# A change to a kernel

A Trainium2 kernel in Tile. Each change is traced through the code before it is run; then its result is given, and at the end why.

## The inputs

From the reference program:

~~~python
kernel_name = 'mk_adj_preln_d4_adj_512_17d222'
~~~

The reference program's inputs, by name, type and shape:

~~~text
x: float32 [128, 64, 512]
adj: float32 [128, 64, 64]
nodemask: float32 [128, 64]
L0_gnn_Wqk: float32 [512, 1024]
L0_gnn_Wv: float32 [512, 512]
L1_gnn_Wq_w: float32 [512, 512]
L1_gnn_Wq_b: float32 [512]
L1_gnn_Wk_w: float32 [512, 512]
L1_gnn_Wk_b: float32 [512]
L1_gnn_Wv_w: float32 [512, 512]
L1_gnn_Wv_b: float32 [512]
L2_gnn_Wq: float32 [512, 512]
L2_gnn_bq: float32 [512]
L2_gnn_Wk: float32 [512, 512]
L2_gnn_bk: float32 [512]
L2_gnn_Wv: float32 [512, 512]
L2_gnn_bv: float32 [512]
L2_gnn_Wo: float32 [512, 512]
L2_gnn_bo: float32 [512]
L3_gnn_Wv: float32 [512, 512]
L3_gnn_bv: float32 [512]
L3_gnn_aw: float32 [1024, 1]
L3_gnn_ab: float32 [1]
L3_gnn_Wk: float32 [3, 512, 512]
L3_gnn_bk: float32 [3, 512]
~~~

## The kernel

This version passes the check below.

~~~python
from contextlib import ExitStack
import concourse.bass as bass
import concourse.tile as tile
from concourse import mybir
from concourse.masks import make_identity
from concourse._compat import with_exitstack
FP = mybir.dt.float32
AF = mybir.ActivationFunctionType
ALU = mybir.AluOpType
AX = mybir.AxisListType
P = 128
N = 64
D = 512
K = D // P
H = 8
TT = 2
T = TT * P
F = D // 2
EPS = 1e-5
@with_exitstack
def kernel_body(ctx: ExitStack, tc: tile.TileContext, a: dict, out: bass.AP):
    nc = tc.nc
    x_d, adj_d, adjT_d = a["x"], a["adj"], a["adjT"]
    n_tok = x_d.shape[0]
    n_blk = n_tok // T
    const = ctx.enter_context(tc.tile_pool(name="const", bufs=1))
    wpool = ctx.enter_context(tc.tile_pool(name="weights", bufs=1))
    big = ctx.enter_context(tc.tile_pool(name="big", bufs=2))
    med = ctx.enter_context(tc.tile_pool(name="med", bufs=3))
    snap = ctx.enter_context(tc.tile_pool(name="snap", bufs=2))
    small = ctx.enter_context(tc.tile_pool(name="small", bufs=3))
    ps_tr = ctx.enter_context(tc.tile_pool(name="ps_tr", bufs=2, space=bass.MemoryType.PSUM))
    ps_mm = ctx.enter_context(tc.tile_pool(name="ps_mm", bufs=4, space=bass.MemoryType.PSUM))
    ps_sc = ctx.enter_context(tc.tile_pool(name="ps_sc", bufs=2, space=bass.MemoryType.PSUM))
    def tokens(ap):
        return ap.rearrange("(t p) d -> p t d", p=P)
    def rows(b: int):
        return slice(b * T, (b + 1) * T)
    def load_x(b: int, source, stage: int):
        x = big.tile([P, TT, D], FP, tag="x", name=f"x{stage}_{b}", bufs=3)
        nc.sync.dma_start(x, tokens(source))
        return x
    def load_adjT(b: int, stage: int):
        adjT = med.tile([P, TT, N], FP, tag="adjT", name=f"adjT{stage}_{b}")
        nc.sync.dma_start(adjT, tokens(adjT_d[rows(b), :]))
        return adjT
    def load_adjq(b: int):
        adjq = med.tile([P, TT, 2, N], FP, tag="adjq", name=f"adjq_{b}")
        aq = adj_d[rows(b), :].rearrange("(t g q) j -> q t g j", g=2, q=N)
        for g in range(2):
            nc.sync.dma_start(adjq[g * N : (g + 1) * N], aq)
        return adjq
    B11, B21, B22, T1, T2, T4, T3 = range(7)
    quarters = ((B11, T3), (B21, B22))
    def slot(place: int, name: str):
        return wpool.tile([P, 7, 2, F], FP, tag=f"w{place}", name=name)
    def formed(w, engine):
        engine.tensor_tensor(w[:, T1], w[:, T3], w[:, B11], ALU.subtract)
        engine.tensor_tensor(w[:, T2], w[:, B22], w[:, T1], ALU.subtract)
        engine.tensor_tensor(w[:, T4], w[:, B21], w[:, T2], ALU.subtract)
        engine.tensor_tensor(w[:, T3], w[:, B22], w[:, T3], ALU.subtract)
    def fetched(name: str, place: int, queue):
        w = slot(place, name)
        for i in range(2):
            for j in range(2):
                queue.dma_start(
                    w[:, quarters[i][j]],
                    a[name][i * F : (i + 1) * F, j * F : (j + 1) * F].rearrange(
                        "(k p) o -> p k o", p=P
                    ),
                )
        return w
    def weight(name: str, place: int, queue):
        w = fetched(name, place, queue)
        formed(w, nc.gpsimd)
        return w
    def column(name: str):
        c = const.tile([P, K], FP, tag=name, name=name)
        nc.sync.dma_start(c, a[name])
        return c
    def row(name: str):
        r = const.tile([P, D], FP, tag=name, name=name)
        nc.sync.dma_start(r, a[name].to_broadcast([P, D]))
        return r
    def factor(ap, which: str, layer: int, queue):
        w = slot({"q": 4, "k": 5}[which], f"{which}_{layer}")
        w = w.rearrange("p s k o -> p (s k o)")[:, : K * D].rearrange("p (k o) -> p k o", k=K)
        for k in range(K):
            queue.dma_start(w[:, k, :], ap[k * P : (k + 1) * P, :])
        return w
    f0 = [factor(a["L0_Wqk"][:, i * D : (i + 1) * D], c, 0, nc.scalar) for i, c in enumerate("qk")]
    first = load_x(0, x_d[rows(0), :], 0), load_adjT(0, 0)
    mcol = const.tile([P, n_tok // P], FP, tag="mcol", name="mcol")
    nc.sync.dma_start(mcol, a["maskcol"])
    b1q, b1k, b2q, b2k = (column(n) for n in ("L1_bq", "L1_bk", "L2_bq", "L2_bk"))
    w0v = fetched("L0_Wv", 1, nc.sync)
    b1v = row("L1_bv")
    ident = const.tile([P, P], FP, tag="ident", name="ident")
    make_identity(nc, ident)
    ones_bd = const.tile([P, P], FP, tag="ones_bd", name="ones_bd")
    nc.gpsimd.memset(ones_bd, 0.0)
    eye = const.tile([P, N], FP, tag="eye", name="eye")
    for g in range(2):
        h = slice(g * N, (g + 1) * N)
        nc.vector.memset(ones_bd[h, h], 1.0)
        nc.vector.tensor_copy(eye[h, :], ident[h, h])
    neghalf = const.tile([P, TT], FP, tag="neghalf", name="neghalf")
    nc.gpsimd.memset(neghalf, -0.5)
    n_bd = 4
    bds = []
    for i in range(n_bd):
        e = const.tile([P, TT, P], FP, tag=f"bd{i}", name=f"bd{i}")
        nc.gpsimd.memset(e, 0.0)
        bds.append(e)
    turn = [0]
    def next_bd():
        turn[0] += 1
        return bds[turn[0] % n_bd]
    def norm_T(x, name: str):
        stats = small.tile([P, TT, 6], FP, tag="stats", name=f"stats_{name}")
        mv = small.tile([P, TT, 2], FP, tag="mv", name=f"mv_{name}")
        for t in range(TT):
            nc.vector.bn_stats(stats[:, t, :], x[:, t, :])
            nc.vector.bn_aggr(mv[:, t, :], stats[:, t, :])
        ve = small.tile([P, TT], FP, tag="ve", name=f"ve_{name}")
        nc.vector.tensor_scalar(ve, mv[:, :, 1], EPS, None, ALU.add)
        rstd = small.tile([P, TT], FP, tag="rstd", name=f"rstd_{name}")
        nc.gpsimd.tensor_tensor(rstd, ve, neghalf, ALU.pow)
        nmr = small.tile([P, TT], FP, tag="nmr", name=f"nmr_{name}")
        nc.vector.scalar_tensor_tensor(nmr, mv[:, :, 0], -1.0, rstd, ALU.mult, ALU.mult)
        hT = big.tile([P, K, T], FP, tag="hT", name=f"hT_{name}")
        hs = []
        for t in range(TT):
            h = med.tile([P, D], FP, tag="h", name=f"h_{name}_{t}", bufs=6)
            hs.append(h)
            nc.scalar.activation(
                h, x[:, t, :], AF.Relu, bias=nmr[:, t : t + 1], scale=rstd[:, t : t + 1]
            )
            pt = ps_tr.tile([P, K, P], FP, tag="tr", name=f"tr_{name}_{t}")
            for k in range(K):
                nc.tensor.transpose(pt[:, k, :], h[:, k * P : (k + 1) * P], ident)
            ht = hT[:, :, t * P : (t + 1) * P]
            if t % 2:
                nc.scalar.copy(ht, pt)
            else:
                nc.vector.tensor_copy(ht, pt)
        return hs, hT
    def sums(hT, name: str, places=("S", "S")):
        A11, A12, A21, A22 = (
            hT[:, j * 2 : (j + 1) * 2, i * P : (i + 1) * P] for i in range(2) for j in range(2)
        )
        (S1, S2), (S3, S4) = (
            (s[:, 0], s[:, 1])
            for s in (
                med.tile([P, 2, 2, P], FP, tag=tag, name=f"S{i}_{name}", bufs=6 if tag == "S" else 3)
                for i, tag in enumerate(places)
            )
        )
        nc.gpsimd.tensor_tensor(S1, A21, A22, ALU.add)
        nc.gpsimd.tensor_tensor(S2, S1, A11, ALU.subtract)
        nc.gpsimd.tensor_tensor(S4, A12, S2, ALU.subtract)
        nc.gpsimd.tensor_tensor(S3, A11, A21, ALU.subtract)
        return {1: (A11, B11), 4: (A22, T4), 5: (S1, T1), 6: (S2, T2),
                2: (A12, B21), 3: (S4, B22), 7: (S3, T3)}
    class Product:
        def __init__(self, name: str, feature_major: bool = False):
            self.name, self.feature_major = name, feature_major
            ab = ps_mm.tile([P, 2, F], FP, tag="mm", name=f"ab_{name}")
            dc = ps_mm.tile([P, 2, F], FP, tag="mm", name=f"dc_{name}")
            self.a, self.b, self.d, self.c = ab[:, 0], ab[:, 1], dc[:, 0], dc[:, 1]
            self.begun = set()
        def add(self, which: int, ops, w, last: bool = True):
            dst, key = {
                1: (self.a, "a"), 2: (self.a, "a"), 6: (self.b, "a"), 7: (self.b, "a"),
                4: (self.d, "d"), 5: (self.c, "d"), 3: (self.c, "d"),
            }[which]
            left, place = ops[which]
            for k in range(2):
                if self.feature_major:
                    for m in range(2):
                        nc.tensor.matmul(
                            dst[:, m * P : (m + 1) * P],
                            w[:, place, k, m * P : (m + 1) * P], left[:, k, :],
                            start=key not in self.begun, stop=last and k == 1, skip_group_check=True,
                        )
                        self.begun.add(key)
                else:
                    nc.tensor.matmul(
                        dst, left[:, k, :], w[:, place, k, :],
                        start=key not in self.begun, stop=last and k == 1, skip_group_check=True,
                    )
                    self.begun.add(key)
        def early(self, ops, w, which=(1, 4, 5, 6), last: bool = True):
            for i in which:
                self.add(i, ops, w, last)
        def keep(self, bias=None):
            def temp(tag):
                return snap.tile([P, F], FP, tag=tag, name=f"{tag}_{self.name}")
            self.p1, self.p5, self.u2, self.u3 = (temp(tag) for tag in ("p1", "p5", "u2", "u3"))
            nc.scalar.copy(self.p1, self.a)
            nc.vector.tensor_tensor(self.u2, self.b, self.p1, ALU.add)
            if bias is None:
                nc.scalar.copy(self.p5, self.c)
            else:
                for m in range(2):
                    f = slice(m * P, (m + 1) * P)
                    nc.scalar.activation(
                        self.p5[:, f], self.c[:, f], AF.Identity, bias=bias[:, 2 + m : 3 + m]
                    )
        def late(self, ops, w, last: bool = True):
            for i in (2, 7, 3):
                self.add(i, ops, w, last)
        def store(self, y):
            nc.vector.tensor_tensor(self.u3, self.b, self.p1, ALU.add)
            nc.vector.tensor_tensor(y[:, 1, :F], self.d, self.u3, ALU.add)
            nc.vector.tensor_tensor(y[:, 0, F:], self.c, self.u2, ALU.add)
            nc.scalar.copy(y[:, 0, :F], self.a)
            nc.gpsimd.tensor_tensor(y[:, 1, F:], self.u3, self.p5, ALU.add)
        def store_T(self, y, bias):
            nc.vector.tensor_tensor(self.u3, self.b, self.p1, ALU.add)
            for m in range(2):
                f = slice(m * P, (m + 1) * P)
                nc.vector.scalar_tensor_tensor(
                    y[:, m, P:], self.d[:, f], bias[:, m : m + 1], self.u3[:, f],
                    ALU.add, ALU.add,
                )
            for m in range(2):
                f = slice(m * P, (m + 1) * P)
                nc.vector.scalar_tensor_tensor(
                    y[:, 2 + m, :P], self.c[:, f], bias[:, 2 + m : 3 + m], self.u2[:, f],
                    ALU.add, ALU.add,
                )
                nc.scalar.activation(
                    y[:, m, :P], self.a[:, f], AF.Identity, bias=bias[:, m : m + 1]
                )
            nc.gpsimd.tensor_tensor(
                y[:, 2:, P:],
                self.u3.rearrange("p (m q) -> p m q", m=2),
                self.p5.rearrange("p (m q) -> p m q", m=2),
                ALU.add,
            )
        def add_to(self, x):
            nc.gpsimd.tensor_tensor(x[:, 0, F:], self.u2, x[:, 0, F:], ALU.add)
            nc.gpsimd.tensor_tensor(x[:, 1, F:], self.p5, x[:, 1, F:], ALU.add)
            nc.vector.tensor_tensor(self.u3, self.b, self.p1, ALU.add)
            nc.gpsimd.tensor_tensor(x[:, 1, :F], self.u3, x[:, 1, :F], ALU.add)
            nc.vector.tensor_tensor(x[:, 0, F:], self.c, x[:, 0, F:], ALU.add)
            nc.vector.tensor_tensor(x[:, 0, :F], self.a, x[:, 0, :F], ALU.add)
            nc.vector.tensor_tensor(x[:, 1, :F], self.d, x[:, 1, :F], ALU.add)
            nc.gpsimd.tensor_tensor(x[:, 1, F:], self.u3, x[:, 1, F:], ALU.add)
    def side_by_side(*parts):
        made = []
        for ops, w, bias, store, name in parts:
            p = Product(name, bias is not None)
            p.early(ops, w)
            p.keep(bias)
            made.append(p)
        for p, (ops, w, bias, store, name) in zip(made, parts):
            p.late(ops, w)
            store(p)
    def products(uT, vT, name: str):
        ps = ps_sc.tile([P, TT, N], FP, tag="sc", name=f"sc_{name}")
        for t in range(TT):
            for g in range(2):
                c = slice(t * P + g * N, t * P + (g + 1) * N)
                for k in range(K):
                    nc.tensor.matmul(
                        ps[g * N : (g + 1) * N, t, :], uT[:, k, c], vT[:, k, c],
                        start=(k == 0), stop=(k == K - 1),
                    )
        return ps
    def graph_sums(e, cols: int, name: str):
        ps = ps_sc.tile([P, cols], FP, tag="sc", name=f"sm_{name}")
        nc.tensor.matmul(ps, ones_bd, e, start=True, stop=True)
        return ps
    def reciprocals(e, eps: float, name: str):
        den = graph_sums(e.rearrange("p t i -> p (t i)"), TT * N, name)
        r = small.tile([P, TT, N], FP, tag="r", name=f"r_{name}", bufs=2)
        rf = r.rearrange("p t i -> p (t i)")
        if eps:
            nc.vector.tensor_scalar(rf, den, eps, None, ALU.add)
            nc.vector.reciprocal(rf, rf)
        else:
            nc.vector.reciprocal(rf, den)
        return r
    def transpose_weight(w, name: str):
        pts = [ps_mm.tile([P, K, P], FP, tag="mm", name=f"tw_{name}_{m}") for m in range(K)]
        for k in range(K):
            for m, pt in enumerate(pts):
                nc.tensor.transpose(pt[:, k, :], w[:, k, m * P : (m + 1) * P], ident)
        for m, pt in enumerate(pts):
            flat = pt.rearrange("p k i -> p (k i)")
            if m % 2:
                nc.scalar.copy(w[:, m, :], flat)
            else:
                nc.vector.tensor_copy(w[:, m, :], flat)
    def folded(aT, bT, layer: int, place: int):
        m = slot(place, f"fold{layer}")
        for i in range(K):
            pm = ps_mm.tile([P, D], FP, tag="mm", name=f"pf_{layer}_{i}")
            for k in range(K):
                nc.tensor.matmul(
                    pm, aT[:, k, i * P : (i + 1) * P], bT[:, k, :],
                    start=(k == 0), stop=(k == K - 1),
                )
            nc.scalar.copy(m[:, quarters[i // 2][0], i % 2, :], pm[:, :F])
            nc.vector.tensor_copy(m[:, quarters[i // 2][1], i % 2, :], pm[:, F:])
        return m
    def setup0():
        for w, c in zip(f0, "qk"):
            transpose_weight(w, f"{c}0")
        m = folded(*f0, 0, 0)
        formed(m, nc.vector)
        formed(w0v, nc.gpsimd)
        msc = const.tile([P, n_tok // P], FP, tag="msc", name="msc")
        nc.vector.tensor_scalar(msc, mcol, float(D) ** -0.5, None, ALU.mult)
        return m, msc
    def setup1():
        w1v = fetched("L1_Wv", 3, nc.sync)
        qT, kT = (factor(a[f"L1_W{c}"], c, 1, nc.sync) for c in "qk")
        for w, c in zip((qT, kT), "qk"):
            transpose_weight(w, f"{c}1")
        m = folded(kT, qT, 1, 2)
        formed(m, nc.gpsimd)
        pu = ps_sc.tile([P, K], FP, tag="sc", name="pu1")
        for i in range(K):
            for k in range(K):
                nc.tensor.matmul(
                    pu[:, i : i + 1], qT[:, k, i * P : (i + 1) * P], b1k[:, k : k + 1],
                    start=(k == 0), stop=(k == K - 1),
                )
        u = const.tile([P, K], FP, tag="u1", name="u1")
        nc.vector.tensor_copy(u, pu)
        bqr = med.tile([P, K, P], FP, tag="pT", name="bqr", bufs=3)
        nc.vector.tensor_copy(bqr, b1q.unsqueeze(2).to_broadcast([P, K, P]))
        pc = ps_mm.tile([P, D], FP, tag="mm", name="pc1")
        for k in range(K):
            nc.tensor.matmul(pc, bqr[:, k, :], kT[:, k, :], start=(k == 0), stop=(k == K - 1))
        c = const.tile([P, D], FP, tag="c1", name="c1")
        nc.scalar.copy(c, pc)
        pd = ps_sc.tile([P, 1], FP, tag="sc", name="pd1")
        for k in range(K):
            nc.tensor.matmul(
                pd, bqr[:, k, :], b1k[:, k : k + 1], start=(k == 0), stop=(k == K - 1)
            )
        d = const.tile([P, 1], FP, tag="d1", name="d1")
        nc.vector.tensor_copy(d, pd)
        formed(w1v, nc.gpsimd)
        return m, u, c, d, w1v, [weight(f"L2_W{c}", 4 + i, nc.sync) for i, c in enumerate("qk")]
    made1 = []
    def layer0(b: int, x, adjT, hs, hT):
        ops = sums(hT, f"0_{b}")
        bd = next_bd()
        for g in range(2):
            h = slice(g * N, (g + 1) * N)
            nc.gpsimd.tensor_tensor(
                bd[h, :, h],
                adjT[h],
                mcol[h, b * TT : (b + 1) * TT].unsqueeze(2).to_broadcast([N, TT, N]),
                ALU.mult,
            )
        aggs = []
        for t in range(TT):
            pa = ps_sc.tile([P, D], FP, tag="sc", name=f"pa_{b}_{t}")
            nc.tensor.matmul(pa, bd[:, t, :], hs[t], start=True, stop=True)
            agg = med.tile([P, D], FP, tag="agg", name=f"agg_{b}_{t}", bufs=2)
            nc.scalar.copy(agg, pa)
            aggs.append(agg)
        gv = big.tile([P, 2, TT, D], FP, tag="qk", name=f"gv_{b}")
        side_by_side(
            (ops, m0, None, lambda p: p.store(gv[:, 0]), f"g0_{b}"),
            (ops, w0v, None, lambda p: p.store(gv[:, 1]), f"v0_{b}"),
        )
        w = small.tile([P, TT], FP, tag="w", name=f"w_{b}")
        for t in range(TT):
            nc.vector.scalar_tensor_tensor(
                aggs[t], gv[:, 0, t, :], msc[:, b * TT + t : b * TT + t + 1], aggs[t],
                ALU.mult, ALU.mult, accum_out=w[:, t : t + 1],
            )
        wd = small.tile([P, TT, N], FP, tag="e", name=f"wd_{b}")
        nc.vector.tensor_tensor(
            wd,
            eye.unsqueeze(1).to_broadcast([P, TT, N]),
            w.unsqueeze(2).to_broadcast([P, TT, N]),
            ALU.mult,
        )
        wrow = graph_sums(wd.rearrange("p t i -> p (t i)"), TT * N, f"w_{b}")
        mx = small.tile([P, TT], FP, tag="mx0", name=f"mx0_{b}")
        nc.vector.tensor_reduce(
            mx, wrow.rearrange("p (t i) -> p t i", t=TT), AX.X, ALU.max
        )
        nc.vector.tensor_tensor(w, w, mx, ALU.subtract)
        ex = small.tile([P, TT], FP, tag="ex", name=f"ex_{b}")
        nc.scalar.activation(ex, w, AF.Exp)
        tot = graph_sums(ex, TT, f"t_{b}")
        att = small.tile([P, TT], FP, tag="att", name=f"att_{b}")
        nc.vector.reciprocal(att, tot)
        nc.vector.tensor_tensor(att, att, ex, ALU.mult)
        for t in range(TT):
            nc.vector.scalar_tensor_tensor(
                x[:, t, :], gv[:, 1, t, :], att[:, t : t + 1], x[:, t, :], ALU.mult, ALU.add
            )
    def layer1(b: int, x, adjT, hs, hT):
        if not made1:
            made1.extend(setup1())
        m1, u1, c1, d1, w1v = made1[:5]
        ops = sums(hT, f"1_{b}")
        gT = big.tile([P, K, T], FP, tag="qk", name=f"gT_{b}")
        v = big.tile([P, TT, D], FP, tag="v", name=f"v1_{b}")
        side_by_side(
            (ops, m1, u1, lambda p: p.store_T(gT, u1), f"g1_{b}"),
            (ops, w1v, None, lambda p: p.store(v), f"v1_{b}"),
        )
        be = small.tile([P, TT], FP, tag="be", name=f"be_{b}")
        for t in range(TT):
            hc = med.tile([P, D], FP, tag="agg", name=f"hc_{b}_{t}", bufs=2)
            nc.vector.scalar_tensor_tensor(
                hc, hs[t], 1.0, c1, ALU.mult, ALU.mult, accum_out=be[:, t : t + 1]
            )
        nc.vector.tensor_scalar(be, be, d1, None, ALU.add)
        s = products(gT, hT, f"1_{b}")
        e = small.tile([P, TT, N], FP, tag="e", name=f"e1_{b}")
        for t in range(TT):
            nc.scalar.activation(e[:, t, :], s[:, t, :], AF.Exp, bias=be[:, t : t + 1])
        nc.vector.tensor_tensor(e, e, adjT, ALU.mult)
        r = reciprocals(e, 0.0, f"1_{b}")
        bd = next_bd()
        for g in range(2):
            h = slice(g * N, (g + 1) * N)
            nc.vector.tensor_tensor(bd[h, :, h], e[h], r[h], ALU.mult)
        for t in range(TT):
            nc.gpsimd.tensor_tensor(x[:, t, :], x[:, t, :], b1v, ALU.add)
        return v, bd
    def layer1_end(b: int, x, v, bd, to):
        for t in range(TT):
            po = ps_sc.tile([P, D], FP, tag="sc", name=f"po1_{b}_{t}")
            nc.tensor.matmul(po, bd[:, t, :], v[:, t, :], start=True, stop=True)
            nc.vector.tensor_tensor(x[:, t, :], po, x[:, t, :], ALU.add)
        nc.sync.dma_start(tokens(to), x)
    hq = H // 2
    def setup2():
        bvc = const.tile([P, K], FP, tag="b2v", name="b2v")
        nc.sync.dma_start(bvc, a["L2_bv"].rearrange("o (k p) -> p (o k)", p=P))
        bo = const.tile([P, D], FP, tag="b2o", name="b2o")
        nc.sync.dma_start(bo, a["L2_bo"].to_broadcast([P, D]))
        wv, wo = fetched("L2_Wv", 0, nc.sync), fetched("L2_Wo", 1, nc.sync)
        formed(wv, nc.gpsimd)
        bvr = med.tile([P, K, P], FP, tag="pT", name="bvr2", bufs=3)
        nc.vector.tensor_copy(bvr, bvc.unsqueeze(2).to_broadcast([P, K, P]))
        pb = ps_mm.tile([P, 2, F], FP, tag="mm", name="pb2")
        for j in range(2):
            for k in range(K):
                nc.tensor.matmul(
                    pb[:, j, :], bvr[:, k, :], wo[:, quarters[k // 2][j], k % 2, :],
                    start=(k == 0), stop=(k == K - 1),
                )
        nc.vector.tensor_tensor(bo, pb.rearrange("p j f -> p (j f)"), bo, ALU.add)
        formed(wo, nc.gpsimd)
        return bo, wv, wo
    def layer2_in(b: int, x, hT):
        bo, w2v, w2o = made2
        ops = sums(hT, f"2_{b}")
        qk = big.tile([P, 2, K, T], FP, tag="qk", name=f"qk_{b}")
        side_by_side(*(
            (ops, w, bias, lambda p, i=i, bias=bias: p.store_T(qk[:, i], bias), f"{'qk'[i]}2_{b}")
            for i, (w, bias) in enumerate(zip(made1[5], (b2q, b2k)))
        ))
        for t in range(TT):
            nc.gpsimd.tensor_tensor(x[:, t, :], x[:, t, :], bo, ALU.add)
        return qk, ops
    def values_part(b: int, ops):
        v = big.tile([P, TT, D], FP, tag="v", name=f"v2_{b}")
        return v, (ops, made2[1], None, lambda p: p.store(v), f"v2_{b}")
    def layer2_scores(b: int, adjq, qk):
        ss = [
            ps_sc.tile([P, TT, hq // 2, 2, N], FP, tag="sc", name=f"s2_{b}_{o}") for o in range(2)
        ]
        for t in range(TT):
            for c in range(hq):
                for g in range(2):
                    tok = slice(t * P + g * N, t * P + (g + 1) * N)
                    for par in range(2):
                        f = slice(par * N, (par + 1) * N)
                        half = par ^ (c % 2)
                        nc.tensor.matmul(
                            ss[c % 2][half * N : (half + 1) * N, t, c // 2, g, :],
                            qk[f, 0, c, tok], qk[f, 1, c, tok],
                            start=True, stop=True,
                        )
        es = []
        for o in range(2):
            e = med.tile([P, TT, hq // 2, 2, N], FP, tag="e2", name=f"e2_{b}_{o}", bufs=3)
            eh = e.rearrange("p t c g j -> p (t c g) j")
            nc.vector.tensor_tensor(
                e.rearrange("p t c g j -> p t c (g j)"),
                ss[o].rearrange("p t c g j -> p t c (g j)"),
                adjq.rearrange("p t g j -> p t (g j)")
                .unsqueeze(2)
                .to_broadcast([P, TT, hq // 2, 2 * N]),
                ALU.mult,
            )
            mx = small.tile([P, TT * hq], FP, tag="mx2", name=f"mx2_{b}_{o}")
            nc.vector.tensor_reduce(mx, eh, AX.X, ALU.max)
            nc.vector.tensor_tensor(
                eh, eh, mx.unsqueeze(2).to_broadcast([P, TT * hq, N]), ALU.subtract
            )
            nc.scalar.activation(e, e, AF.Exp, scale=0.25)
            r = small.tile([P, TT * hq], FP, tag="r2", name=f"r2_{b}_{o}")
            nc.vector.tensor_reduce(r, eh, AX.X, ALU.add)
            nc.vector.reciprocal(r, r)
            nc.gpsimd.tensor_tensor(
                eh, eh, r.unsqueeze(2).to_broadcast([P, TT * hq, N]), ALU.mult
            )
            es.append(e)
        return es
    def layer2_context(b: int, v, es):
        pTs = []
        for o, e in enumerate(es):
            pt = ps_tr.tile([P, TT, hq // 2, P], FP, tag="tr", name=f"tr2_{b}_{o}")
            for t in range(TT):
                for c in range(hq // 2):
                    nc.tensor.transpose(
                        pt[:, t, c, :], e[:, t, c].rearrange("p g j -> p (g j)"), ident
                    )
            pT = med.tile([P, TT, hq // 2, P], FP, tag="pT", name=f"pT_{b}_{o}", bufs=3)
            nc.scalar.copy(pT, pt)
            pTs.append(pT)
        pcs = [
            ps_sc.tile([P, hq, TT, N], FP, tag="sc", name=f"pc_{b}_{g}") for g in range(2)
        ]
        for o in range(2):
            for t in range(TT):
                for c in range(o, hq, 2):
                    for par in range(2):
                        f = (2 * c + par) * N
                        q = (par ^ o) * N
                        for g in range(2):
                            h = slice(g * N, (g + 1) * N)
                            nc.tensor.matmul(
                                pcs[g][par * N : (par + 1) * N, c, t, :],
                                v[h, t, f : f + N], pTs[o][h, t, c // 2, q : q + N],
                                start=True, stop=True,
                            )
        cT = big.tile([P, K, T], FP, tag="hT", name=f"cT_{b}")
        cg = cT.rearrange("p c (t g q) -> p c t g q", t=TT, g=2)
        for g in range(2):
            nc.scalar.copy(cg[:, :, :, g, :], pcs[g])
        return cT
    def out_part(b: int, x, cT):
        return sums(cT, f"c_{b}"), made2[2], None, lambda p: p.add_to(x), f"o2_{b}"
    def setup3():
        aw = const.tile([P, K, 2], FP, tag="aw", name="aw")
        nc.sync.dma_start(aw, a["L3_aw"])
        bv = const.tile([P, K], FP, tag="bv3", name="bv3")
        nc.sync.dma_start(bv, a["L3_bv"])
        ab = const.tile([P, 1], FP, tag="ab", name="ab")
        nc.sync.dma_start(ab, a["L3_ab"].to_broadcast([P, 1]))
        halves = []
        for i in range(2):
            w = big.tile([P, K // 2, D], FP, tag="v", name=f"w3vT_{i}")
            nc.sync.dma_start(
                w,
                a["L3_WvT"][i * D // 2 : (i + 1) * D // 2, :].rearrange("(k p) o -> p k o", p=P),
            )
            halves.append(w)
        us = []
        for s in range(2):
            awr = med.tile([P, K, P], FP, tag="pT", name=f"awr{s}", bufs=3)
            nc.vector.tensor_copy(awr, aw[:, :, s : s + 1].to_broadcast([P, K, P]))
            pu = ps_sc.tile([P, D], FP, tag="sc", name=f"pu{s}")
            for k in range(K):
                nc.tensor.matmul(
                    pu, awr[:, k, :], halves[k // 2][:, k % 2, :],
                    start=(k == 0), stop=(k == K - 1),
                )
            u = const.tile([P, D], FP, tag=f"u3{s}", name=f"u3{s}")
            nc.scalar.copy(u, pu)
            us.append(u)
        bvr = med.tile([P, K, P], FP, tag="pT", name="bvr", bufs=3)
        nc.vector.tensor_copy(bvr, bv.unsqueeze(2).to_broadcast([P, K, P]))
        pc = ps_sc.tile([P, 2], FP, tag="sc", name="pc3")
        for k in range(K):
            nc.tensor.matmul(pc, bvr[:, k, :], aw[:, k, :], start=(k == 0), stop=(k == K - 1))
        cc = small.tile([P, 2], FP, tag="cc", name="cc", bufs=1)
        nc.vector.tensor_copy(cc, pc)
        c3 = const.tile([P, 1], FP, tag="c3", name="c3")
        nc.vector.tensor_tensor(c3, cc[:, 0:1], cc[:, 1:2], ALU.add)
        nc.vector.tensor_tensor(c3, c3, ab, ALU.add)
        bs = const.tile([P, D], FP, tag="bs", name="bs")
        nc.sync.dma_start(bs, a["L3_bk"][0:1, :].to_broadcast([P, D]))
        for i in range(1, 3):
            bi = med.tile([P, D], FP, tag="agg", name=f"bk{i}", bufs=2)
            nc.sync.dma_start(bi, a["L3_bk"][i : i + 1, :].to_broadcast([P, D]))
            nc.gpsimd.tensor_tensor(bs, bs, bi, ALU.add)
        return us, c3, bs
    def layer3_in(b: int, source):
        x, adjT = load_x(b, source, 3), load_adjT(b, 3)
        us, c3, _ = made3
        hs, hT = norm_T(x, f"3_{b}")
        sij = small.tile([P, 2, TT], FP, tag="sij", name=f"sij_{b}")
        for s in (1, 0):
            for t in range(TT):
                hu = med.tile([P, D], FP, tag="agg", name=f"hu_{b}_{s}_{t}", bufs=2)
                nc.vector.scalar_tensor_tensor(
                    hu, hs[t], 1.0, us[s], ALU.mult, ALU.mult,
                    accum_out=sij[:, s, t : t + 1],
                )
        di = small.tile([P, TT, N], FP, tag="e", name=f"di_{b}")
        nc.vector.tensor_tensor(
            di,
            eye.unsqueeze(1).to_broadcast([P, TT, N]),
            sij[:, 1, :].unsqueeze(2).to_broadcast([P, TT, N]),
            ALU.mult,
        )
        pi = graph_sums(di.rearrange("p t i -> p (t i)"), TT * N, f"i_{b}")
        sj = small.tile([P, TT], FP, tag="sj", name=f"sj_{b}")
        nc.vector.tensor_scalar(sj, sij[:, 0, :], c3, None, ALU.add)
        e = di
        nc.vector.tensor_tensor(
            e,
            pi.rearrange("p (t i) -> p t i", t=TT),
            sj.unsqueeze(2).to_broadcast([P, TT, N]),
            ALU.add,
        )
        nc.vector.scalar_tensor_tensor(e, e, 0.2, e, ALU.mult, ALU.max)
        nc.scalar.activation(e, e, AF.Exp)
        nc.vector.tensor_tensor(e, e, adjT, ALU.mult)
        r = reciprocals(e, 1e-12, f"3_{b}")
        tt = med.tile([P, TT, 2, N], FP, tag="tt", name=f"tt_{b}", bufs=2)
        nc.vector.tensor_tensor(tt[:, :, 0, :], e, r, ALU.mult)
        pn = ps_sc.tile([P, TT, N], FP, tag="sc", name=f"pn_{b}")
        for t in range(TT):
            for g in range(2):
                h = slice(g * N, (g + 1) * N)
                nc.tensor.matmul(
                    pn[h, t, :], tt[h, t, 0, :], ident[h, h], start=True, stop=True
                )
        tn = small.tile([P, TT, N], FP, tag="r", name=f"tn_{b}", bufs=2)
        nc.scalar.copy(tn, pn)
        p2 = ps_sc.tile([P, TT, N], FP, tag="sc", name=f"p2_{b}")
        for t in range(TT):
            for g in range(2):
                h = slice(g * N, (g + 1) * N)
                nc.tensor.matmul(
                    p2[h, t, :], tn[h, t, :], tt[h, t, 0, :], start=True, stop=True
                )
        nc.scalar.copy(tt[:, :, 1, :], p2)
        z = big.tile([P, 2, K, T], FP, tag="qk", name=f"z_{b}")
        for t in range(TT):
            pz = [
                ps_tr.tile([P, 2, K, N], FP, tag="tr", name=f"pz_{b}_{t}_{g}") for g in range(2)
            ]
            for c in range(K):
                for g in range(2):
                    h = slice(g * N, (g + 1) * N)
                    nc.tensor.matmul(
                        pz[g][:, :, c, :], hs[t][h, c * P : (c + 1) * P], tt[h, t],
                        start=True, stop=True,
                    )
            for g in range(2):
                c = t * P + g * N
                nc.scalar.copy(z[:, :, :, c : c + N], pz[g])
        other = ("e2", "pT", "pT" if b % 2 else "e2")
        return x, [
            sums(m, f"3_{b}_{i}", ("S", other[i]))
            for i, m in enumerate((hT, z[:, 0], z[:, 1]))
        ]
    def layer3_out(b: int, x, ops):
        p = Product(f"y3_{b}")
        for i in range(3):
            p.early(ops[i], w3[i], (1, 5, 6), i == 2)
        p.keep()
        for i in range(3):
            p.early(ops[i], w3[i], (4,), i == 2)
        bs = made3[2]
        y = big.tile([P, TT, D], FP, tag="v", name=f"y_{b}")
        nc.vector.tensor_tensor(y[:, 1, :F], p.d, bs[:, :F], ALU.add)
        nc.gpsimd.tensor_tensor(y[:, 0, F:], p.u2, bs[:, F:], ALU.add)
        nc.gpsimd.tensor_tensor(y[:, 1, F:], p.p5, bs[:, F:], ALU.add)
        for i in range(3):
            p.late(ops[i], w3[i], i == 2)
        nc.vector.tensor_tensor(p.u3, p.b, p.p1, ALU.add)
        y1 = y[:, 1, :].rearrange("p (j f) -> p j f", j=2)
        nc.vector.tensor_tensor(
            y1, y1, p.u3.unsqueeze(1).to_broadcast([P, 2, F]), ALU.add
        )
        nc.vector.tensor_tensor(y[:, 0, :F], p.a, bs[:, :F], ALU.add)
        nc.vector.tensor_tensor(y[:, 0, F:], p.c, y[:, 0, F:], ALU.add)
        for t in range(TT):
            nc.vector.scalar_tensor_tensor(
                x[:, t, :], y[:, t, :], 0.0, x[:, t, :], ALU.max, ALU.add
            )
        nc.sync.dma_start(tokens(out[rows(b), :]), x)
    x1 = [tc.dram_tile([T, D], FP, name=f"x1_{b}") for b in range(n_blk)]
    x2 = [tc.dram_tile([T, D], FP, name=f"x2_{b}") for b in range(n_blk)]
    steps = [(layer, b0 + i) for b0 in range(0, n_blk, 2) for layer in (0, 1) for i in (0, 1)]
    loaded = {0: first}
    normed = {}
    def prepare(i: int):
        layer, b = steps[i]
        if b not in loaded:
            loaded[b] = load_x(b, x_d[rows(b), :], 0), load_adjT(b, 0)
        normed[i] = norm_T(loaded[b][0], f"{layer}_{b}")
    prepare(0)
    m0, msc = setup0()
    open_end = []
    for i, (layer, b) in enumerate(steps):
        if i + 1 < len(steps):
            prepare(i + 1)
        if layer == 0:
            layer0(b, *loaded[b], *normed[i])
        else:
            attention = layer1(b, *loaded[b], *normed[i])
        for end in open_end:
            layer1_end(*end)
        open_end = [] if layer == 0 else [(b, loaded[b][0], *attention, x1[b])]
        if i == len(steps) - 3:
            made2 = setup2()
    loaded2, normed2 = {}, {}
    def prepare2(b: int):
        if b < n_blk:
            loaded2[b] = load_x(b, x1[b], 2), load_adjq(b)
            normed2[b] = norm_T(loaded2[b][0], f"2_{b}")[1]
    w3 = []
    made3 = None
    prepare2(0)
    for end in open_end:
        layer1_end(*end)
    qk, ops = layer2_in(0, loaded2[0][0], normed2[0])
    v, part = values_part(0, ops)
    side_by_side(part)
    prepare2(1)
    w3 += [weight(f"L3_Wk{i}", 2 + i, nc.sync) for i in range(2)]
    for b in range(n_blk):
        x, adjq = loaded2[b]
        es = layer2_scores(b, adjq, qk)
        parts = []
        if b + 1 < n_blk:
            qk, ops = layer2_in(b + 1, loaded2[b + 1][0], normed2[b + 1])
        else:
            w3.append(weight("L3_Wk2", 4, nc.sync))
            now, ahead = ahead, layer3_in(1, x2[1])
            layer3_out(0, *now)
        cT = layer2_context(b, v, es)
        if b + 1 < n_blk:
            v, part = values_part(b + 1, ops)
            parts.append(part)
            prepare2(b + 2)
        side_by_side(*parts, out_part(b, x, cT))
        nc.sync.dma_start(tokens(x2[b]), x)
        if b == n_blk - 3:
            made3 = setup3()
        if b == n_blk - 2:
            ahead = layer3_in(0, x2[0])
    for b in range(1, n_blk):
        now = ahead
        if b + 1 < n_blk:
            ahead = layer3_in(b + 1, x2[b + 1])
        layer3_out(b, *now)
def _laid_out(i):
    def column(b):
        return b.reshape(K, P).T
    x = i["x"]
    g, n, d = x.shape
    return {
        "x": x.reshape(g * n, d),
        "adj": i["adj"].reshape(g * n, n),
        "adjT": i["adj"].transpose(0, 2, 1).reshape(g * n, n),
        "nodemask": i["nodemask"],
        "maskcol": i["nodemask"].reshape(g * n // P, P).T,
        "L0_Wqk": i["L0_gnn_Wqk"],
        "L0_Wv": i["L0_gnn_Wv"],
        "L1_Wq": i["L1_gnn_Wq_w"].T,
        "L1_Wk": i["L1_gnn_Wk_w"].T,
        "L1_Wv": i["L1_gnn_Wv_w"].T,
        "L1_bq": column(i["L1_gnn_Wq_b"]),
        "L1_bk": column(i["L1_gnn_Wk_b"]),
        "L1_bv": i["L1_gnn_Wv_b"].reshape(1, D),
        "L2_Wq": i["L2_gnn_Wq"].T,
        "L2_Wk": i["L2_gnn_Wk"].T,
        "L2_Wv": i["L2_gnn_Wv"].T,
        "L2_Wo": i["L2_gnn_Wo"].T,
        "L2_bq": column(i["L2_gnn_bq"]),
        "L2_bk": column(i["L2_gnn_bk"]),
        "L2_bv": i["L2_gnn_bv"].reshape(1, D),
        "L2_bo": i["L2_gnn_bo"].reshape(1, D),
        "L3_WvT": i["L3_gnn_Wv"].T,
        "L3_bv": column(i["L3_gnn_bv"]),
        "L3_aw": i["L3_gnn_aw"].reshape(2, K, P).transpose(2, 1, 0),
        "L3_ab": i["L3_gnn_ab"].reshape(1, 1),
        "L3_Wk0": i["L3_gnn_Wk"][0],
        "L3_Wk1": i["L3_gnn_Wk"][1],
        "L3_Wk2": i["L3_gnn_Wk"][2],
        "L3_bk": i["L3_gnn_bk"],
    }
def kernel(**inputs):
    import numpy as _np
    import concourse.bacc as _bacc
    import concourse.tile as _tile
    from concourse import mybir as _mybir
    from concourse.bass_utils import run_bass_kernel_spmd as _run
    nc = _bacc.Bacc("TRN2", target_bir_lowering=False, num_devices=1)
    arrays, args = {}, {}
    for name, v in _laid_out({k: _np.asarray(v) for k, v in inputs.items()}).items():
        v = _np.ascontiguousarray(v)
        arrays[f"in_{name}_dram"] = v
        args[name] = nc.dram_tensor(
            f"in_{name}_dram", v.shape, _mybir.dt.from_np(v.dtype), kind="ExternalInput"
        ).ap()
    shape = inputs["x"].shape
    out = nc.dram_tensor("out_0_dram", (shape[0] * shape[1], shape[2]), FP, kind="ExternalOutput").ap()
    with _tile.TileContext(nc) as tc:
        kernel_body(tc, args, out)
    r = _run(nc, [arrays], core_ids=[0])
    return r.results[0]["out_0_dram"].reshape(shape)
~~~

## The check

Each version is built for the chip and then run in the instruction-level simulator with its race detector on. The run must end, and the outputs must be finite and agree with the reference within bounds. A version can fail by a data race, a semaphore race, a deadlock, NaN or inf, wrong values, a read of memory that it has not written, or a refusal by the build. The simulator fills memory that was never written with NaN and refuses most reads of bytes that still belong to an earlier tile. Tile gives a tile its slot at its first write; tiles of one tag take their slots in the order in which the code first writes them, while other ready work may be reordered; a deadlock over slots is found when the kernel is built.

## Change 1, to the kernel above

~~~diff
--- before.py
+++ after.py
@@ -37,7 +37,7 @@
     def rows(b: int):
         return slice(b * T, (b + 1) * T)
     def load_x(b: int, source, stage: int):
-        x = big.tile([P, TT, D], FP, tag="x", name=f"x{stage}_{b}", bufs=3)
+        x = big.tile([P, TT, D], FP, tag="x", name=f"x{stage}_{b}", bufs=4)
         nc.sync.dma_start(x, tokens(source))
         return x
     def load_adjT(b: int, stage: int):
@@ -106,7 +106,7 @@
         nc.vector.tensor_copy(eye[h, :], ident[h, h])
     neghalf = const.tile([P, TT], FP, tag="neghalf", name="neghalf")
     nc.gpsimd.memset(neghalf, -0.5)
-    n_bd = 4
+    n_bd = 2
     bds = []
     for i in range(n_bd):
         e = const.tile([P, TT, P], FP, tag=f"bd{i}", name=f"bd{i}")
@@ -116,7 +116,7 @@
     def next_bd():
         turn[0] += 1
         return bds[turn[0] % n_bd]
-    def norm_T(x, name: str):
+    def norm(x, name: str):
         stats = small.tile([P, TT, 6], FP, tag="stats", name=f"stats_{name}")
         mv = small.tile([P, TT, 2], FP, tag="mv", name=f"mv_{name}")
         for t in range(TT):
@@ -128,7 +128,6 @@
         nc.gpsimd.tensor_tensor(rstd, ve, neghalf, ALU.pow)
         nmr = small.tile([P, TT], FP, tag="nmr", name=f"nmr_{name}")
         nc.vector.scalar_tensor_tensor(nmr, mv[:, :, 0], -1.0, rstd, ALU.mult, ALU.mult)
-        hT = big.tile([P, K, T], FP, tag="hT", name=f"hT_{name}")
         hs = []
         for t in range(TT):
             h = med.tile([P, D], FP, tag="h", name=f"h_{name}_{t}", bufs=6)
@@ -136,6 +135,10 @@
             nc.scalar.activation(
                 h, x[:, t, :], AF.Relu, bias=nmr[:, t : t + 1], scale=rstd[:, t : t + 1]
             )
+        return hs
+    def transposed(hs, name: str):
+        hT = big.tile([P, K, T], FP, tag="hT", name=f"hT_{name}")
+        for t, h in enumerate(hs):
             pt = ps_tr.tile([P, K, P], FP, tag="tr", name=f"tr_{name}_{t}")
             for k in range(K):
                 nc.tensor.transpose(pt[:, k, :], h[:, k * P : (k + 1) * P], ident)
@@ -144,7 +147,10 @@
                 nc.scalar.copy(ht, pt)
             else:
                 nc.vector.tensor_copy(ht, pt)
-        return hs, hT
+        return hT
+    def norm_T(x, name: str):
+        hs = norm(x, name)
+        return hs, transposed(hs, name)
     def sums(hT, name: str, places=("S", "S")):
         A11, A12, A21, A22 = (
             hT[:, j * 2 : (j + 1) * 2, i * P : (i + 1) * P] for i in range(2) for j in range(2)
@@ -248,7 +254,8 @@
             nc.vector.tensor_tensor(x[:, 0, :F], self.a, x[:, 0, :F], ALU.add)
             nc.vector.tensor_tensor(x[:, 1, :F], self.d, x[:, 1, :F], ALU.add)
             nc.gpsimd.tensor_tensor(x[:, 1, F:], self.u3, x[:, 1, F:], ALU.add)
-    def side_by_side(*parts):
+    def side_by_side(*parts, between=()):
+        between = iter(between)
         made = []
         for ops, w, bias, store, name in parts:
             p = Product(name, bias is not None)
@@ -256,6 +263,8 @@
             p.keep(bias)
             made.append(p)
         for p, (ops, w, bias, store, name) in zip(made, parts):
+            for act in next(between, ()):
+                act()
             p.late(ops, w)
             store(p)
     def products(uT, vT, name: str):
@@ -313,7 +322,7 @@
         formed(m, nc.vector)
         formed(w0v, nc.gpsimd)
         msc = const.tile([P, n_tok // P], FP, tag="msc", name="msc")
-        nc.vector.tensor_scalar(msc, mcol, float(D) ** -0.5, None, ALU.mult)
+        nc.vector.tensor_scalar(msc, mcol, -(float(D) ** -0.5), None, ALU.mult)
         return m, msc
     def setup1():
         w1v = fetched("L1_Wv", 3, nc.sync)
@@ -336,7 +345,7 @@
         pc = ps_mm.tile([P, D], FP, tag="mm", name="pc1")
         for k in range(K):
             nc.tensor.matmul(pc, bqr[:, k, :], kT[:, k, :], start=(k == 0), stop=(k == K - 1))
-        c = const.tile([P, D], FP, tag="c1", name="c1")
+        c = const.tile([P, D], FP, tag="u30", name="c1")
         nc.scalar.copy(c, pc)
         pd = ps_sc.tile([P, 1], FP, tag="sc", name="pd1")
         for k in range(K):
@@ -348,7 +357,7 @@
         formed(w1v, nc.gpsimd)
         return m, u, c, d, w1v, [weight(f"L2_W{c}", 4 + i, nc.sync) for i, c in enumerate("qk")]
     made1 = []
-    def layer0(b: int, x, adjT, hs, hT):
+    def layer0(b: int, x, adjT, hs, hT, between):
         ops = sums(hT, f"0_{b}")
         bd = next_bd()
         for g in range(2):
@@ -370,6 +379,7 @@
         side_by_side(
             (ops, m0, None, lambda p: p.store(gv[:, 0]), f"g0_{b}"),
             (ops, w0v, None, lambda p: p.store(gv[:, 1]), f"v0_{b}"),
+            between=between,
         )
         w = small.tile([P, TT], FP, tag="w", name=f"w_{b}")
         for t in range(TT):
@@ -385,14 +395,19 @@
             ALU.mult,
         )
         wrow = graph_sums(wd.rearrange("p t i -> p (t i)"), TT * N, f"w_{b}")
-        mx = small.tile([P, TT], FP, tag="mx0", name=f"mx0_{b}")
+        mn = small.tile([P, TT], FP, tag="mx0", name=f"mn0_{b}")
         nc.vector.tensor_reduce(
-            mx, wrow.rearrange("p (t i) -> p t i", t=TT), AX.X, ALU.max
+            mn, wrow.rearrange("p (t i) -> p t i", t=TT), AX.X, ALU.min
         )
-        nc.vector.tensor_tensor(w, w, mx, ALU.subtract)
+        nc.vector.tensor_tensor(w, w, mn, ALU.subtract)
+        tot = small.tile([P, TT], FP, tag="tot", name=f"tot_{b}")
+        for t in range(TT):
+            nc.scalar.activation(
+                wd[:, t, :], wrow[:, t * N : (t + 1) * N], AF.Exp, bias=mn[:, t : t + 1],
+                scale=-1.0, accum_out=tot[:, t : t + 1],
+            )
         ex = small.tile([P, TT], FP, tag="ex", name=f"ex_{b}")
-        nc.scalar.activation(ex, w, AF.Exp)
-        tot = graph_sums(ex, TT, f"t_{b}")
+        nc.scalar.activation(ex, w, AF.Exp, scale=-1.0)
         att = small.tile([P, TT], FP, tag="att", name=f"att_{b}")
         nc.vector.reciprocal(att, tot)
         nc.vector.tensor_tensor(att, att, ex, ALU.mult)
@@ -400,7 +415,7 @@
             nc.vector.scalar_tensor_tensor(
                 x[:, t, :], gv[:, 1, t, :], att[:, t : t + 1], x[:, t, :], ALU.mult, ALU.add
             )
-    def layer1(b: int, x, adjT, hs, hT):
+    def layer1(b: int, x, adjT, hs, hT, between):
         if not made1:
             made1.extend(setup1())
         m1, u1, c1, d1, w1v = made1[:5]
@@ -410,6 +425,7 @@
         side_by_side(
             (ops, m1, u1, lambda p: p.store_T(gT, u1), f"g1_{b}"),
             (ops, w1v, None, lambda p: p.store(v), f"v1_{b}"),
+            between=between,
         )
         be = small.tile([P, TT], FP, tag="be", name=f"be_{b}")
         for t in range(TT):
@@ -423,19 +439,29 @@
         for t in range(TT):
             nc.scalar.activation(e[:, t, :], s[:, t, :], AF.Exp, bias=be[:, t : t + 1])
         nc.vector.tensor_tensor(e, e, adjT, ALU.mult)
-        r = reciprocals(e, 0.0, f"1_{b}")
-        bd = next_bd()
-        for g in range(2):
-            h = slice(g * N, (g + 1) * N)
-            nc.vector.tensor_tensor(bd[h, :, h], e[h], r[h], ALU.mult)
-        for t in range(TT):
-            nc.gpsimd.tensor_tensor(x[:, t, :], x[:, t, :], b1v, ALU.add)
-        return v, bd
-    def layer1_end(b: int, x, v, bd, to):
-        for t in range(TT):
-            po = ps_sc.tile([P, D], FP, tag="sc", name=f"po1_{b}_{t}")
-            nc.tensor.matmul(po, bd[:, t, :], v[:, t, :], start=True, stop=True)
-            nc.vector.tensor_tensor(x[:, t, :], po, x[:, t, :], ALU.add)
+        return v, e
+    def layer1_end(b: int, x, v, e, to):
+        half = [slice(g * N, (g + 1) * N) for g in range(2)]
+        po = [ps_sc.tile([P, D], FP, tag="sc", name=f"po1_{b}_{t}") for t in range(TT)]
+        den = ps_mm.tile([P, TT], FP, tag="mm", name=f"den1_{b}")
+        for t in range(TT):
+            for g in range(2):
+                nc.tensor.matmul(
+                    den[half[g ^ t], t : t + 1], e[half[g], t, :], ones_bd[half[g], g * N : g * N + 1],
+                    start=True, stop=True,
+                )
+        for t in range(TT):
+            for g in range(2):
+                nc.tensor.matmul(
+                    po[t][half[g ^ t]], e[half[g], t, :], v[half[g], t, :], start=True, stop=True
+                )
+        r = small.tile([P, TT], FP, tag="r1", name=f"r1_{b}")
+        nc.vector.reciprocal(r, den)
+        for t, g in ((0, None), (1, 0), (1, 1)):
+            at, to_ = (slice(0, P),) * 2 if g is None else (half[1 - g], half[g])
+            nc.vector.scalar_tensor_tensor(
+                x[to_, t, :], po[t][at], r[at, t : t + 1], x[to_, t, :], ALU.mult, ALU.add
+            )
         nc.sync.dma_start(tokens(to), x)
     hq = H // 2
     def setup2():
@@ -700,27 +726,36 @@
         layer, b = steps[i]
         if b not in loaded:
             loaded[b] = load_x(b, x_d[rows(b), :], 0), load_adjT(b, 0)
-        normed[i] = norm_T(loaded[b][0], f"{layer}_{b}")
+        normed[i] = norm(loaded[b][0], f"{layer}_{b}")
+    def turned(i: int):
+        layer, b = steps[i]
+        normed[i] = normed[i], transposed(normed[i], f"{layer}_{b}")
     prepare(0)
+    turned(0)
     m0, msc = setup0()
     open_end = []
     for i, (layer, b) in enumerate(steps):
+        between = [[], []]
         if i + 1 < len(steps):
             prepare(i + 1)
+            between[1] = [lambda: turned(i + 1)]
+        between[0] = [lambda end=end: layer1_end(*end) for end in open_end]
         if layer == 0:
-            layer0(b, *loaded[b], *normed[i])
+            layer0(b, *loaded[b], *normed[i], between)
+            open_end = []
         else:
-            attention = layer1(b, *loaded[b], *normed[i])
-        for end in open_end:
-            layer1_end(*end)
-        open_end = [] if layer == 0 else [(b, loaded[b][0], *attention, x1[b])]
+            attention = layer1(b, *loaded[b], *normed[i], between)
+            open_end = [(b, loaded[b][0], *attention, x1[b])]
         if i == len(steps) - 3:
             made2 = setup2()
     loaded2, normed2 = {}, {}
     def prepare2(b: int):
         if b < n_blk:
             loaded2[b] = load_x(b, x1[b], 2), load_adjq(b)
-            normed2[b] = norm_T(loaded2[b][0], f"2_{b}")[1]
+            for t in range(TT):
+                x = loaded2[b][0]
+                nc.gpsimd.tensor_tensor(x[:, t, :], x[:, t, :], b1v, ALU.add)
+            normed2[b] = norm_T(x, f"2_{b}")[1]
     w3 = []
     made3 = None
     prepare2(0)
~~~

### Trace

1. Diff, in order.
 - `load_x`: tag "x" goes from 3 to 4 slots.
 - `n_bd` goes from 4 to 2, dropping two const tiles.
 - `norm_T` splits into `norm` and `transposed` (tags h, hT, tr).
 - `side_by_side` runs callbacks before each `late`.
 - `msc` is negated.
 - `c1` moves to const tag "u30", shared with setup3.
 - layer0: max becomes min. A ScalarE accumulator output into new tag "tot" replaces a matmul.
 - layer1 returns the raw `e`, without reciprocal, block-diagonal tile or bias.
 - `layer1_end`: new `den` (ps_mm), two `po` (ps_sc), `r` (small "r1"), and three `scalar_tensor_tensor` with crossed halves.
 - Main loop: `turned` and `layer1_end` become callbacks.
 - `prepare2` adds `b1v`.

2. Space per partition, in bytes.
 - weights: 6 x 14336 = 86016.
 - big: x 16384, hT 8192, qk 16384, v 8192, total 49152.
 - med: adjT 1536, adjq 3072, h 12288, S 12288, agg 4096, pT 6144, e2 6144, tt 2048, total 47616.
 - snap: 8192.
 - const: b1v 2048, ident 512, ones_bd 512, eye 256, bd 2048, u30/u31 4096, b2o 2048, bs 2048, plus about 900 of columns, about 14470.
 - small: e 1536, r 1024, and short tags at 32 or 64 bytes a slot, about 4300.
 - The sum is near 209750 against about 212,800. The change itself is +4096 - 2048 - 2048 plus about 192, so there is room.

3. layer0 softmax. `msc` negative makes w the negated logit, and `wrow` holds the 64 negated logits. `ALU.min` gives mn = -max. `AF.Exp, bias=mn, scale=-1.0` yields exp(logit - max), and `accum_out` sums 64 of them, the old `tot`. For `ex`, w - mn scaled by -1 gives logit - max. The numbers hold. `wd` is overwritten after `graph_sums` reads it, an order Tile tracks.

4. `c1` under "u30": its last reader is layer1 of the last block. The next tile of that tag is first written in `setup3`, inside the layer 2 loop. No cycle.

5. Two bd tiles: only layer0 takes one now, and only diagonal blocks are written, so the zero blocks survive. Reuse two turns later waits for the `pa` matmuls.

6. `lambda: turned(i + 1)` reads i when called, which is inside the same trip, so i is right. `normed[i+1]` becomes (hs, hT) before the next trip unpacks it. Trip 0 has `turned(0)` in front. On the last trip `between[1]` stays empty.

7. Can `den` deadlock? At the first callback both products hold all four mm slots: ab and dc of g, ab and dc of v. `den` is a fifth tile and waits for product 0, whose release follows `late` and `store`. Those are later in the code but depend on nothing in `layer1_end`, and ready work may pass a blocked first write. The two `po` tiles take both sc slots, but `late` and `store` need no sc slot. After that store frees a bank, `den` is written, `r` follows, and `po` is drained. No cycle is closed.

8. Lifetimes: `e1_b` in tag "e" (3 slots) lives one step further, meeting only one new "e" tile. v has 2 slots: v1_0 and v1_1 fit. x has four slots for current, next and the pending end. These close.

9. Bias: `b1v` leaves layer1 and is added in `prepare2` to the loaded x before both norm and residual. Every b passes there once, so values agree.

10. `layer1_end` matmuls: out row i = sum over j of e[j,t,i] v[j], with `den` the same sum against ones.
 - t=0: g=0 reads rows 0-63 and writes partitions 0-63; g=1 reads 64-127 and writes 64-127.
 - t=1: g=0 writes 64-127, g=1 writes 0-63.
 - `po[t]` is a bank per t, so each quadrant of it sees one row tile.
 - `den` is a single bank. `den[half[g ^ t], t : t + 1]` has t=0,g=1 write partitions 64-127 from row tile 64, then t=1,g=0 write partitions 64-127 from row tile 0.

11. Is that pair ordered? The PSUM page of the Trainium skill says that TensorE writes from different row tiles of one tiling mode into one bank and quadrant collide, and that with 1-2 columns the sums go silently wrong. Both matmuls sit on one queue, which gives issue order and no completion wait. `den` is therefore exposed to a bank conflict, a fault at run time.

12. VectorE update, each operand's start:
 - t=0: `at` = `to_` = 0:128, all at partition 0.
 - t=1, g=0: `po[1][64:128]` in PSUM at 64, `r[64:128, 1:2]` in SBUF at 64, `x[0:64, 1, :]` in SBUF at 0, output x at 0.
 - t=1, g=1: `r` at 0, x at 64.
 Is the PSUM shift a problem? No: there is one PSUM tensor input, and an output may start elsewhere. The SBUF pair is another matter: the pointer scalar and in1 are both in SBUF and start 64 partitions apart.

13. The VectorE page of the Trainium skill states that the compiler back end compares the start partitions of SBUF inputs, pointer scalar included, for `scalar_tensor_tensor`, and refuses with NCC_IBIR297 when they differ. The exemption is for a pointer scalar in PSUM. Here `r = small.tile(...)` is SBUF, so nothing excuses it. Every block emits two such instructions. In step 12, t=0 is legal; both t=1 forms are not.

14. Other moved operands: in layer 3, `hs` and `hT` still come through `norm_T`. `ones_bd[half[g], g*N : g*N+1]` reads the block set to 1.0, column 0 for g=0 and column 64 for g=1. Both start at the same row as `e`.

15. Weighing. Two faults come from the crossed halves of `den` and `r`: an operand mismatch that holds on every schedule and is met while building, and a row-tile conflict in the `den` bank that only a run would show. The build stands first, so refusal over `r[at, t : t + 1]` against `x[to_, t, :]` is forecast. The bank conflict is the runner-up if the build lets the operands through.

Verdict before the run: the build refuses it (chance of passing: 14 in 100).

### Result

The version failed with a data race.

~~~text
PsumBankConflict: PSUM bank conflict (core 0): PE WRITE(den1_0_925) and the earlier PE WRITE(den1_0_925) both use PSUM bank 3, partitions 64-95, and nothing orders them: the earlier instruction is PE instruction #317 and engine PE is only synchronized with PE instructions through #308. PSUM collision: two Tensor Engine matmuls from different row tiles (stationary operands at SBUF partitions 64 and 0, tiling mode 64x64) write the same PSUM bank quadrant (partitions 64-127 and 64-127) without ordering. The PE array runs different row tiles of one tiling mode concurrently; on trn2 this is NRT error 1004 (PSUM_COLLISION) at 4 or more fp32 columns per matmul and silently wrong sums at 1-2 columns.
Prior Instruction I-927 :  PE Matmult out=[dt.float32@den1_0_925_set+128:[[2, 64], [1, 1]]] in=[dt.float32@ones_bd_118_set+8256:[[128, 64], [1, 1]], dt.float32@e1_0_848_set+8192:[[128, 64], [1, 64]]] start_tensor_calc=True stop_tensor_calc=True tile_size=(64, 64) tile_position=(64, 64) 
Current Instruction I-928 :  PE Matmult out=[dt.float32@den1_0_925_set+129:[[2, 64], [1, 1]]] in=[dt.float32@ones_bd_118_set:[[128, 64], [1, 1]], dt.float32@e1_0_848_set+64:[[128, 64], [1, 64]]] start_tensor_calc=True stop_tensor_calc=True tile_size=(64, 64) tile_position=(0, 64) 
~~~

## Trying a fix

Step 11 found it: I-927 (row tile 64) and I-928 (row tile 0) both write `den1_0`, bank 3, partitions 64-127. `den` needs one row tile per quadrant; uncrossing it fits both columns in one tile. `r` must follow, which also mends step 13's operands.

~~~diff
--- before.py
+++ after.py
@@ -448,5 +448,5 @@
             for g in range(2):
                 nc.tensor.matmul(
-                    den[half[g ^ t], t : t + 1], e[half[g], t, :], ones_bd[half[g], g * N : g * N + 1],
+                    den[half[g], t : t + 1], e[half[g], t, :], ones_bd[half[g], g * N : g * N + 1],
                     start=True, stop=True,
                 )
@@ -461,5 +461,5 @@
             at, to_ = (slice(0, P),) * 2 if g is None else (half[1 - g], half[g])
             nc.vector.scalar_tensor_tensor(
-                x[to_, t, :], po[t][at], r[at, t : t + 1], x[to_, t, :], ALU.mult, ALU.add
+                x[to_, t, :], po[t][at], r[to_, t : t + 1], x[to_, t, :], ALU.mult, ALU.add
             )
         nc.sync.dma_start(tokens(to), x)
~~~

Row tile 0 now writes only partitions 0-63 of `den` and row tile 64 only 64-127, in both columns. Each sum lands on its token's own partition, so `r[to_]` matches `x[to_]` while `po` stays crossed in separate banks. Tile counts and space do not move. The remaining risk is a later fault that the stop in block 0 hid, such as the shifted PSUM operand. Chance of passing: 87 in 100.

The patched version passed the check.

The pass confirms that uncrossed `den` is free of the bank conflict and that no later fault stopped the run; the patched version was not run on a chip. The patch cures the fault. It gives up only the swapped halves of `den` at t=1, whose two matmuls now use the array tiles of t=0; `po` stays crossed. The hunk on `r` was not tested alone. One `den` tile per t would be another place for a fix.

## Why change 1 failed

The deciding rule is in the message and on the Trainium skill's PSUM page: two row tiles of one tiling mode must not write one bank quadrant unordered, and queue order does not order them. Different columns do not help. The pair t=0, g=0 and t=1, g=1 has the same shape on partitions 0-63. A chip would be harmed: with one column per matmul the page gives silently wrong sums. Before the change, `layer1_end` and `graph_sums` used full 128-row matmuls.

The trace in hindsight. Steps 10 and 11 reached the fault and the exact pair. Step 15 went wrong by ranking a build refusal first. It assumed that NCC_IBIR297, which the page quoted in step 13 assigns to the compiler back end, is raised by this check's build. The failing version, with `r[at, t : t + 1]` beside `x[to_, t, :]`, was built and ran as far as I-928, so this build does not refuse those operands. By the page the compiler back end would refuse them. The patched version reads `r[to_, t : t + 1]`, so its SBUF operands start together and its pass says nothing about the old pairing.

Step 1 gave all three `scalar_tensor_tensor` crossed halves, but only the two at t=1 cross. Step 8 said that `e1_b` meets one new "e" tile, but where a next step exists `layer1_end` reads it in that step's `side_by_side`, before the code writes that step's own "e" tile, so in code order it meets none.

To carry over. When matmuls contract over only part of the array's rows, as the half-height ones here do, list (operand start partition, tiling mode, output quadrant, bank) for each one: two row tiles of one tiling mode must not meet in one bank quadrant unordered, even at different columns. Before ranking a refusal first, check which tool raises it.
